# A change to a kernel

A Trainium2 kernel in raw Bass. Each change is traced through the code before it is run; then its result is given, and at the end why.

## The inputs

The reference program's inputs, by name, type and shape:

~~~text
x: float32 [32, 128, 512]
ctx_2048: float32 [32, 128, 512]
mask_BxS2_bk0: bool [32, 128]
L0_ffn_w1: float32 [2048, 512]
L0_ffn_b1: float32 [2048]
L0_ffn_ln_g: float32 [2048]
L0_ffn_ln_b: float32 [2048]
L0_ffn_w2: float32 [512, 2048]
L0_ffn_b2: float32 [512]
~~~

## The kernel

This version passes the check below.

~~~python
from contextlib import ExitStack
import numpy as np
import concourse.bass as bass
from concourse import mybir
ALU = mybir.AluOpType
ACT = mybir.ActivationFunctionType
F32 = mybir.dt.float32
BF16 = mybir.dt.bfloat16
F16 = mybir.dt.float16
U8 = mybir.dt.uint8
I16 = mybir.dt.int16
AX_X = mybir.AxisListType.X
P = 128
EPS = 1e-5
CLIP = 1e-5
QMAX = 127.0
MASKED = 1e30
FLOOR = 2.0 ** 93
HALF_OFFSET = 1536.0
ROUND = 1.5 * 2.0 ** 23
MAGIC = ROUND + float(0x6600)
G = 4
TURN_BEFORE_SUMS = (-2, -2)
Q1_BEFORE_SUMS = (-5, -5)
SUMS_BEFORE_TURN = (0, 1, 0, 1)
SUMS_BEFORE_Q1 = (4, 3, 4, 3)
Q1_BEFORE_TURN = (-3, -4, -4, -3)
TURN_BEFORE_Q1 = (2, 2, 3, 3)
READ_BEFORE_SCORES = (-3, -2, -2, -2)
SCORES_BEFORE_READ = (1, 1, 2, 1)
SQUARE_BEFORE_VARIANCE = (-3, -2, -3, -3)
VARIANCE_BEFORE_SQUARE = (2, 2, 2, 1)
def build(nc, x_in, xT_in, ctx_in, ctxT_in, mask_in, w1T_in, b1_in, g_in, b_in, w2T_in, b2_in, out):
    NT, _, D = x_in.shape
    FF = w1T_in.shape[1]
    DC = D // P
    FC = FF // P
    HALF = FF // 2
    CH = 512
    SCALE = float(D) ** -0.5
    WN = D * FF
    BW = FF // P
    XR = 16
    HR = 8
    PART_OF_ROW = (0, 1, 2, 0, 1, 0)
    ROWS = len(PART_OF_ROW)
    assert NT % G == 0 and D == CH and FF == 4 * CH and DC == 4
    with ExitStack() as stack:
        def sb(name, shape, dt=F32):
            return stack.enter_context(nc.sbuf_tensor(name, shape, dt))
        def sem(name):
            return stack.enter_context(nc.semaphore(name))
        w1q = sb("w1q", [P, DC, FF], BF16)
        w2q = sb("w2q", [P, FC, D], BF16)
        gain = sb("gain", [P, FF])
        beta = sb("beta", [P, FF])
        b2bc = sb("b2bc", [P, D])
        rows = sb("rows", [ROWS, FF], BF16)
        braw = sb("braw", [P, BW])
        bpart = sb("bpart", [P, 3, BW], BF16)
        ident = sb("ident", [P, P])
        ident_b = sb("ident_b", [P, P], BF16)
        ident_h = sb("ident_h", [P, P], F16)
        ones = sb("ones", [P, P])
        ones_b = sb("ones_b", [1, P], BF16)
        c_less = sb("c_less", [P, 1])
        c_round = sb("c_round", [P, 1])
        c_neghalf = sb("c_neghalf", [P, 2])
        wsum = sb("wsum", [P, 2, 4])
        wtot = sb("wtot", [P, 2])
        wmean = sb("wmean", [P, 2])
        wscale = sb("wscale", [P, 2])
        w_z = sb("w_z", [P, 1])
        w_out = sb("w_out", [P, 1])
        xs = sb("xs", [P, XR, D])
        ctx = sb("ctx", [P, 2, D])
        ctxT = sb("ctxT", [P, 4, DC, P])
        mask = sb("mask", [1, 2, G, P], U8)
        maskb = sb("maskb", [1, 2, G, P], BF16)
        xT = sb("xT", [P, 2, DC, P])
        score = sb("score", [P, 4, P + 1])
        prob = sb("prob", [P, 4, P + 1])
        probT = sb("probT", [P, 2, P])
        csum = sb("csum", [P, 2, 2, P])
        xc = sb("xc", [P, 3, D])
        q1T = sb("q1T", [P, 4, D], BF16)
        brows = sb("brows", [ROWS, 4, P], BF16)
        hid = sb("hid", [P, HR, FF])
        q2T = sb("q2T", [P, 2, FF], BF16)
        junk = sb("junk", [P, FF], BF16)
        w1raw = hid[:, 0:4, :]
        w2raw = hid[:, 4:8, :]
        def col(name, n=1):
            return sb(name, [P, NT] if n == 1 else [P, NT, n])
        st1 = col("st1", 6); mv1 = col("mv1", 2); pv1 = col("pv1"); nm1 = col("nm1"); rs1 = col("rs1")
        nmax = col("nmax"); nbias = col("nbias"); psum_p = col("psum_p"); rsum = col("rsum")
        st2 = col("st2", 6); mv2 = col("mv2", 2); pv2 = col("pv2"); rho = col("rho")
        am1 = col("am1"); c1 = col("c1"); rc1 = col("rc1"); kq1 = col("kq1"); zs = col("zs")
        rc1_r = col("rc1_r")
        bcols = sb("bcols", [P, NT, ROWS], BF16)
        gsum = col("gsum"); nmu = col("nmu"); vsum = col("vsum"); ve = col("ve"); rstd = col("rstd")
        ysum = col("ysum"); pk = col("pk"); kap = col("kap")
        am2 = col("am2"); c2 = col("c2"); rc2 = col("rc2"); kq2 = col("kq2"); inv2 = col("inv2")
        z_ps = [stack.enter_context(nc.psum_tensor(f"z{h}", [P, HALF], F32)) for h in range(2)]
        ba = stack.enter_context(nc.psum_tensor("ba", [P, CH], F32))
        bb = stack.enter_context(nc.psum_tensor("bb", [P, CH], F32))
        acc = [stack.enter_context(nc.psum_tensor(f"acc{i}", [P, CH], F32)) for i in range(2)]
        probT_ps = ba[:, 0:P]
        csum_ps = ba[:, 0:2 * P]
        q1T_ps = ba[:, 0:D // 2].bitcast(F16)
        brows_ps = ba[0:ROWS, 384:384 + P // 2].bitcast(BF16)
        score_ps = bb[:, 0:P]
        read_ps = bb[:, :]
        tot_ps = acc[1][:, 0:2]
        s_x = [sem(f"x_landed{i}") for i in range(XR)]
        s_out = [sem(f"out_stored{i}") for i in range(XR)]
        s_ctx = [sem(f"ctx_landed{i}") for i in range(2)]
        s_ctxT = [sem(f"ctxT_landed{i}") for i in range(4)]
        s_xT = [sem(f"xT_landed{i}") for i in range(2)]
        s_mask = [sem(f"mask_landed{i}") for i in range(2)]
        s_w1 = [sem(f"w1_landed{c}") for c in range(4)]
        s_w2 = [sem(f"w2_landed{c}") for c in range(4)]
        s_gain = sem("gain_landed"); s_beta = sem("beta_landed"); s_b2 = sem("b2_landed")
        s_braw = sem("b1_landed"); s_rows = sem("b1_rows_laid")
        s_const = sem("constants_set"); s_ident = sem("identities_set")
        s_bsplit = sem("b1_split_steps")
        s_wsum = [sem(f"weight_sums{k}") for k in range(2)]
        s_wtot = [sem(f"weight_total{k}") for k in range(2)]
        s_wall = [sem(f"weight_sum_all{k}") for k in range(2)]
        s_wmean = [sem(f"weight_mean{k}") for k in range(2)]
        s_wsc = [sem(f"weight_scale{k}") for k in range(2)]
        s_wfac = [sem(f"weight_factor{k}") for k in range(2)]
        s_w1q = [sem(f"w1_quantised{q}") for q in range(4)]
        s_w2q = [sem(f"w2_quantised{c}") for c in range(4)]
        s_st1 = sem("x_stats"); s_mv1 = sem("x_mean_var"); s_pv1 = sem("x_var_eps"); s_rs1 = sem("x_rstd")
        s_maskb = sem("mask_bias_ready")
        s_score = sem("scores_ready"); s_centred = sem("scores_centred")
        s_nmax = sem("row_max"); s_nb = sem("softmax_bias"); s_prob = sem("probs_ready")
        s_rsum = sem("prob_sum_inverse"); s_pTp = sem("probs_transposed"); s_turn = sem("turned_ready"); s_csp = sem("column_sums_made"); s_csum = sem("column_sums")
        s_read = sem("readout_ready"); s_x1 = sem("x1_ready"); s_st2 = sem("x1_stats"); s_mv2 = sem("x1_mean_var")
        s_pv2 = sem("x1_var_eps"); s_rho = sem("rho_ready"); s_xc = sem("x1_centred"); s_x1b = sem("x1_plus_b2")
        s_am1 = sem("x1_absmax"); s_c1 = sem("q1_clip"); s_rc1 = sem("q1_inverse"); s_kq1 = sem("q1_scale")
        s_zs = sem("z_scale"); s_bsp = sem("b1_factor_parts"); s_q1 = sem("q1_ready")
        s_q1Tp = sem("q1_transposed"); s_q1T = sem("q1T_ready"); s_brow = sem("b1_rows_ready")
        s_gelu = sem("gelu_ready"); s_nmu = sem("gelu_mean")
        s_var = sem("gelu_var_sum"); s_ve = sem("gelu_var_eps"); s_rstd = sem("gelu_rstd")
        s_u = sem("gained"); s_l = sem("normed"); s_am2 = sem("norm_absmax"); s_sq = sem("norm_square_sum")
        s_pk = sem("norm_power"); s_kap = sem("kappa_ready"); s_c2 = sem("q2_clip"); s_rc2 = sem("q2_inverse")
        s_kq2 = sem("q2_scale"); s_inv2 = sem("out_scale");
        s_o = sem("out_ready")
        s_z = [sem(f"z_ready{h}") for h in range(2)]
        s_silu = [sem(f"silu_ready{h}") for h in range(2)]
        s_q2 = sem("q2_ready"); s_q2T = sem("q2T_ready")
        s_q2Tp = [sem(f"q2_transposed{i}") for i in range(2)]
        s_acc = [sem(f"acc_ready{h}") for h in range(2)]
        block = stack.enter_context(nc.Block())
        def wait(eng, semaphore, value):
            if value > 0:
                eng.wait_ge(semaphore, value)
        def on(t, operation, *more):
            if 0 <= t < NT:
                operation(t, *more)
        def landed(t, ring):
            return 16 * (t // ring + 1)
        def q1_of(t):
            return xc[:, t % 3, :].bitcast(F16).rearrange("p (n h) -> p n h", h=2)
        def q2_of(t):
            return hid[:, t % HR, 0:HALF].bitcast(I16)
        def q2T_of(t):
            return q2T[:, t % 2, :].rearrange("p (c t) -> p c t", t=P)
        def half(h):
            return slice(h * HALF, (h + 1) * HALF)
        @block.sync
        def _(sp):
            def load_x(t):
                if t >= XR:
                    sp.wait_ge(s_out[t % XR], landed(t - XR, XR))
                sp.dma_start(xs[:, t % XR, :], x_in[t, :, :]).then_inc(s_x[t % XR], 16)
            def load_xT(t):
                wait(sp, s_score, t - 1)
                sp.dma_start(xT[:, t % 2, :, :], xT_in[t, :, :, :]).then_inc(s_xT[t % 2], 16)
            def load_ctxT(t):
                wait(sp, s_score, t - 3)
                wait(sp, s_csp, t // 2 - 1)
                sp.dma_start(ctxT[:, t % 4, :, :], ctxT_in[t, :, :, :]).then_inc(s_ctxT[t % 4], 16)
            def load_ctx(t):
                wait(sp, s_read, t - 1)
                sp.dma_start(ctx[:, t % 2, :], ctx_in[t, :, :]).then_inc(s_ctx[t % 2], 16)
            def load_mask(g):
                wait(sp, s_maskb, g - 1)
                sp.dma_start(mask[:, g % 2, :, :], mask_in[g, :, :, :]).then_inc(s_mask[g % 2], 16)
            def load_w1(c):
                sp.dma_start(w1raw[:, c, :], w1T_in[c * P:(c + 1) * P, :]).then_inc(s_w1[c], 16)
            def load_w2(c):
                sp.dma_start(w2raw[:, c, :].rearrange("p (c d) -> p c d", d=D),
                             w2T_in[c * CH:(c + 1) * CH, :].rearrange("(c p) d -> p c d", p=P)).then_inc(s_w2[c], 16)
            def transpose_q2(t):
                sp.wait_ge(s_q2, t + 1)
                wait(sp, s_acc[1], t - 1)
                sp.dma_start(q2T_of(t).bitcast(I16), q2_of(t), transpose=True).then_inc(s_q2Tp[t % 2], 16)
            def store(t):
                sp.wait_ge(s_o, t + 1)
                sp.dma_start(out[t, :, :], xs[:, t % XR, :]).then_inc(s_out[t % XR], 16)
            def load_b1():
                sp.dma_start(braw[:, :], b1_in.rearrange("o (p j) -> (o p) j", j=BW)).then_inc(s_braw, 16)
            def load_b2():
                sp.dma_start(b2bc[:, :], b2_in.to_broadcast((P, D))).then_inc(s_b2, 16)
            def load_gain():
                sp.dma_start(gain[:, :], g_in.to_broadcast((P, FF))).then_inc(s_gain, 16)
            def load_beta():
                sp.dma_start(beta[:, :], b_in.to_broadcast((P, FF))).then_inc(s_beta, 16)
            def lay_b1_rows():
                for r, k in enumerate(PART_OF_ROW):
                    sp.wait_ge(s_bsplit, 6)
                    sp.dma_start(rows[r:r + 1, :], bpart[:, k, :]).then_inc(s_rows, 16)
            load_w1(2)
            load_w1(1)
            load_w1(3)
            load_w1(0)
            load_ctxT(0)
            load_mask(0)
            load_x(0)
            load_ctxT(1)
            load_x(1)
            load_x(2)
            load_xT(0)
            load_xT(1)
            load_b1()
            load_ctxT(2)
            load_x(3)
            load_w2(0)
            load_x(4)
            load_x(5)
            load_xT(2)
            load_mask(1)
            load_ctx(0)
            load_ctxT(3)
            load_b2()
            load_xT(3)
            load_ctx(1)
            load_w2(2)
            load_ctxT(4)
            load_x(6)
            load_xT(4)
            load_ctx(2)
            load_ctxT(5)
            load_w2(3)
            load_ctx(3)
            load_xT(5)
            load_w2(1)
            lay_b1_rows()
            load_gain()
            load_ctx(4)
            load_x(7)
            load_beta()
            load_x(8)
            for g in range(NT // G + 5):
                t = G * g
                on(t - 5, transpose_q2)
                on(t + 6, load_ctxT)
                on(t + 7, load_ctxT)
                on(t + 6, load_xT)
                on(t + 8, load_ctxT)
                if g + 2 < NT // G:
                    load_mask(g + 2)
                on(t - 7, store)
                on(t + 7, load_xT)
                on(t + 8, load_xT)
                on(t + 5, load_ctx)
                on(t - 6, store)
                on(t + 9, load_x)
                on(t + 6, load_ctx)
                on(t + 7, load_ctx)
                on(t + 9, load_ctxT)
                on(t - 4, transpose_q2)
                on(t - 5, store)
                on(t - 3, transpose_q2)
                on(t + 10, load_x)
                on(t + 11, load_x)
                on(t + 9, load_xT)
                on(t - 2, transpose_q2)
                on(t + 8, load_ctx)
                on(t - 4, store)
                on(t + 12, load_x)
            for i in range(XR):
                sp.wait_ge(s_out[i], 16 * (NT // XR))
        @block.tensor
        def _(pe):
            def weight_total(k):
                pe.wait_ge(s_const, 1)
                pe.wait_ge(s_wtot[k], 1)
                pe.matmul(tot_ps[:, k:k + 1], ones[:, :], wtot[:, k:k + 1], start=True, stop=True).then_inc(s_wall[k], 1)
            def scores(t):
                wait(pe, s_x1, t + READ_BEFORE_SCORES[t % G] + 1)
                wait(pe, s_centred, t)
                pe.wait_ge(s_maskb, t // G + 1)
                pe.matmul(score_ps, ones_b[:, :], maskb[:, t // G % 2, t % G, :], start=True, stop=False)
                pe.wait_ge(s_ctxT[t % 4], landed(t, 4))
                pe.wait_ge(s_xT[t % 2], landed(t, 2))
                for c in range(DC):
                    mm = pe.matmul(score_ps, xT[:, t % 2, c, :], ctxT[:, t % 4, c, :], start=False, stop=(c == DC - 1))
                mm.then_inc(s_score, 1)
            def column_sums(t):
                if t == 0:
                    pe.wait_ge(s_const, 1)
                wait(pe, s_csum, t // 2)
                wait(pe, s_turn, min(t + TURN_BEFORE_SUMS[t % G // 2], NT - 1) + 1)
                wait(pe, s_q1T, min(t + Q1_BEFORE_SUMS[t % G // 2], NT - 1) + 1)
                pe.wait_ge(s_ctxT[t % 4], landed(t, 4))
                pe.wait_ge(s_ctxT[t % 4 + 1], landed(t, 4))
                for c in range(DC):
                    mm = pe.matmul(csum_ps, ones[:, :], ctxT[:, t % 4:t % 4 + 2, c, :], start=(c == 0), stop=(c == DC - 1))
                mm.then_inc(s_csp, 1)
            def turn_probs(t):
                if t == 0:
                    pe.wait_ge(s_ident, 2)
                wait(pe, s_turn, t)
                wait(pe, s_csum, (min(t + SUMS_BEFORE_TURN[t % G], NT - 2) + 2) // 2)
                wait(pe, s_q1T, min(t + Q1_BEFORE_TURN[t % G], NT - 1) + 1)
                pe.wait_ge(s_prob, t + 1)
                pe.transpose(probT_ps, prob[:, t % 4, 0:P], ident[:, :]).then_inc(s_pTp, 1)
            def readout(t):
                pe.wait_ge(s_centred, min(t + SCORES_BEFORE_READ[t % G], NT - 1) + 1)
                wait(pe, s_x1, t)
                pe.wait_ge(s_ctx[t % 2], landed(t, 2))
                pe.wait_ge(s_turn, t + 1)
                pe.matmul(read_ps, probT[:, t % 2, :], ctx[:, t % 2, :], start=True, stop=True).then_inc(s_read, 1)
            def transpose_q1(t):
                wait(pe, s_q1T, t)
                if t == 0:
                    pe.wait_ge(s_ident, 3)
                wait(pe, s_turn, min(t + TURN_BEFORE_Q1[t % G], NT - 1) + 1)
                wait(pe, s_csum, (min(t + SUMS_BEFORE_Q1[t % G], NT - 2) + 2) // 2)
                pe.wait_ge(s_q1, t + 1)
                q1 = q1_of(t)
                for c in range(DC):
                    pe.transpose(q1T_ps[:, c * P:(c + 1) * P], q1[:, c * P:(c + 1) * P, 0], ident_h[:, :])
                pe.wait_ge(s_bsp, 4 * (t // 2 + 1))
                pe.transpose(brows_ps, bcols[:, t, :], ident_b[:, :]).then_inc(s_q1Tp, 1)
            def first_product(t, h):
                if t == 0:
                    pe.wait_ge(s_rows, 16 * ROWS)
                    pe.wait_ge(s_w1q[2 * h], 3)
                    pe.wait_ge(s_w1q[2 * h + 1], 3)
                wait(pe, s_silu[h], t)
                pe.wait_ge(s_brow, t + 1)
                pe.wait_ge(s_q1T, t + 1)
                for c in range(2):
                    f0 = h * HALF + c * CH
                    pe.matmul(z_ps[h][:, c * CH:(c + 1) * CH], brows[:, t % 4, :], rows[:, f0:f0 + CH],
                              start=True, stop=False)
                for k in range(DC):
                    for c in range(2):
                        f0 = h * HALF + c * CH
                        mm = pe.matmul(z_ps[h][:, c * CH:(c + 1) * CH], q1T[:, t % 4, k * P:(k + 1) * P],
                                       w1q[:, k, f0:f0 + CH], start=False, stop=(k == DC - 1))
                mm.then_inc(s_z[h], 1)
            def second_product(t, h):
                if t == 0:
                    for c in range(4):
                        pe.wait_ge(s_w2q[c], 3)
                    pe.wait_ge(s_wmean[1], 1)
                if h == 0:
                    wait(pe, s_o, t - 1)
                pe.wait_ge(s_q2T, t + 1)
                for c in range(h * FC // 2, (h + 1) * FC // 2):
                    mm = pe.matmul(acc[t % 2][:, :], q2T[:, t % 2, c * P:(c + 1) * P], w2q[:, c, :],
                                   start=(c == 0), stop=(c == FC - 1))
                mm.then_inc(s_acc[h], 1)
            for g in range(-5, NT // G + 5):
                t = G * g
                on(t + 2, readout)
                on(t + 3, turn_probs)
                on(t - 8, second_product, 1)
                on(t, first_product, 1)
                on(t + 3, readout)
                on(t + 1, transpose_q1)
                on(t, first_product, 0)
                on(t - 7, second_product, 0)
                on(t - 7, second_product, 1)
                on(t + 5, scores)
                on(t + 4, turn_probs)
                on(t - 6, second_product, 0)
                if g == 0:
                    weight_total(1)
                on(t + 4, readout)
                on(t + 1, first_product, 1)
                on(t - 6, second_product, 1)
                on(t + 6, column_sums)
                on(t + 6, scores)
                on(t - 5, second_product, 0)
                if g == -3:
                    weight_total(0)
                on(t + 5, turn_probs)
                on(t - 5, second_product, 1)
                on(t + 2, transpose_q1)
                on(t + 1, first_product, 0)
                on(t + 5, readout)
                on(t + 6, turn_probs)
                on(t + 2, first_product, 1)
                on(t + 3, transpose_q1)
                on(t + 2, first_product, 0)
                on(t + 7, scores)
                on(t + 8, column_sums)
                on(t + 3, first_product, 1)
                on(t + 8, scores)
                on(t + 3, first_product, 0)
                on(t - 4, second_product, 0)
                on(t + 4, transpose_q1)
        @block.scalar
        def _(act):
            def weight_sum(raw, k, landed_sem, c):
                act.wait_ge(landed_sem[c], 16)
                unread = w2q[:, 8 * k + 2 * c:8 * k + 2 * c + 4, :].rearrange("p a d -> p (a d)")
                act.activation(unread, raw[:, c, :], ACT.Abs, accum_out=wsum[:, k, c:c + 1]).then_inc(s_wsum[k], 1)
            def round_w1(q):
                act.wait_ge(s_wsc[0], 1)
                ww = w1raw[:, :, q * CH:(q + 1) * CH]
                act.activation(ww, ww, ACT.Identity, bias=c_round[:, 0:1], scale=wscale[:, 0:1]).then_inc(s_w1q[q], 1)
            def exp_scores(t):
                act.wait_ge(s_nb, t + 1)
                wait(act, s_pTp, t - 3)
                act.activation(prob[:, t % 4, :], score[:, t % 4, :], ACT.Exp, bias=nbias[:, t:t + 1],
                               scale=rs1[:, t:t + 1], accum_out=psum_p[:, t:t + 1]).then_inc(s_prob, 1)
            def copy_sums(t):
                act.wait_ge(s_csp, t // 2 + 1)
                wait(act, s_centred, t - 2)
                act.activation(csum[:, t // 2 % 2, :, :].rearrange("p a b -> p (a b)"), csum_ps, ACT.Copy).then_inc(s_csum, 1)
            def copy_probT(t):
                act.wait_ge(s_pTp, t + 1)
                wait(act, s_read, t - 1)
                act.activation(probT[:, t % 2, :], probT_ps, ACT.Copy).then_inc(s_turn, 1)
            def copy_q1T(t):
                act.wait_ge(s_q1Tp, t + 1)
                wait(act, s_z[0], t - 3)
                wait(act, s_z[1], t - 3)
                act.activation(brows[:, t % 4, :], brows_ps, ACT.Copy).then_inc(s_brow, 1)
                act.activation(q1T[:, t % 4, :], q1T_ps, ACT.Identity, bias=c_less[:, 0:1]).then_inc(s_q1T, 1)
            def silu(t, h):
                act.wait_ge(s_z[h], t + 1)
                act.wait_ge(s_zs, t + 1)
                if t < 4:
                    for q in range(4):
                        act.wait_ge(s_w1q[q], 3)
                elif t < 8:
                    for c in range(4):
                        act.wait_ge(s_w2q[c], 3)
                if t >= HR:
                    act.wait_ge(s_q2Tp[t % 2], landed(t - HR, 2))
                act.activation(hid[:, t % HR, half(h)], z_ps[h][:, :], ACT.Silu, scale=zs[:, t:t + 1]).then_inc(s_silu[h], 1)
            def gelu(t):
                act.wait_ge(s_silu[0], t + 1)
                act.wait_ge(s_silu[1], t + 1)
                hh = hid[:, t % HR, :]
                act.activation(hh, hh, ACT.Gelu, accum_out=gsum[:, t:t + 1]).then_inc(s_gelu, 1)
            def variance(t):
                act.wait_ge(s_gelu, t + 1)
                wait(act, s_var, t)
                wait(act, s_sq, t + SQUARE_BEFORE_VARIANCE[t % G] + 1)
                act.activation(junk[:, :], hid[:, t % HR, :], ACT.Square, bias=gsum[:, t:t + 1], scale=-float(FF),
                               accum_out=vsum[:, t:t + 1]).then_inc(s_var, 1)
            def square_l(t):
                act.wait_ge(s_l, t + 1)
                wait(act, s_sq, t)
                act.wait_ge(s_var, min(t + VARIANCE_BEFORE_SQUARE[t % G], NT - 1) + 1)
                act.activation(junk[:, :], hid[:, t % HR, :], ACT.Square, accum_out=ysum[:, t:t + 1]).then_inc(s_sq, 1)
            act.wait_ge(s_const, 1)
            for g in range(-5, NT // G + 5):
                t = G * g
                on(t - 13, silu, 1)
                if g == 0:
                    round_w1(3)
                on(t - 9, copy_probT)
                on(t - 14, variance)
                on(t - 13, silu, 0)
                on(t - 16, square_l)
                on(t - 11, copy_q1T)
                on(t - 12, silu, 1)
                on(t - 12, silu, 0)
                on(t - 13, gelu)
                if g == 2:
                    round_w1(2)
                on(t - 8, copy_probT)
                if g == 2:
                    round_w1(0)
                on(t - 13, variance)
                on(t - 12, gelu)
                on(t - 15, square_l)
                on(t - 7, exp_scores)
                on(t - 6, copy_sums)
                on(t - 12, variance)
                on(t - 14, square_l)
                on(t - 7, copy_probT)
                on(t - 6, exp_scores)
                if g == 2:
                    weight_sum(w2raw, 1, s_w2, 0)
                on(t - 11, silu, 1)
                on(t - 10, copy_q1T)
                on(t - 11, silu, 0)
                on(t - 6, copy_probT)
                on(t - 13, square_l)
                on(t - 10, silu, 1)
                if g == 2:
                    weight_sum(w2raw, 1, s_w2, 2)
                if g == -5:
                    weight_sum(w1raw, 0, s_w1, 2)
                if g == -4:
                    weight_sum(w1raw, 0, s_w1, 0)
                on(t - 9, copy_q1T)
                on(t - 10, silu, 0)
                on(t - 11, gelu)
                on(t - 4, copy_sums)
                on(t - 11, variance)
                on(t - 10, gelu)
                on(t - 5, exp_scores)
                on(t - 8, copy_q1T)
                on(t - 4, exp_scores)
        @block.gpsimd
        def _(pool):
            pool.memset(ident[:, :], 0.0).then_inc(s_ident, 1)
            pool.wait_ge(s_ident, 1)
            pool.affine_select(out=ident[:, :], in_=ident[:, :], compare_op=ALU.not_equal, fill=1.0, base=0,
                               pattern=[[-1, P]], channel_multiplier=1).then_inc(s_ident, 1)
            for constant, value in ((c_less, -HALF_OFFSET), (c_round, ROUND), (c_neghalf, -0.5), (ones, 1.0)):
                pool.memset(constant[:, :], value)
            pool.memset(score[:, :, P:P + 1], -FLOOR)
            pool.memset(ones_b[:, :], 1.0).then_inc(s_const, 1)
            def mask_bias(g):
                if g == 0:
                    pool.wait_ge(s_const, 1)
                pool.wait_ge(s_mask[g % 2], landed(g, 2))
                wait(pool, s_score, G * (g - 1))
                pool.tensor_scalar(maskb[:, g % 2, :, :], mask[:, g % 2, :, :], MASKED, -MASKED,
                                   ALU.mult, ALU.add).then_inc(s_maskb, 1)
            def x_rstd(t):
                two = slice(t, t + 2)
                pool.wait_ge(s_mv1, t + 2)
                pool.tensor_scalar(pv1[:, two], mv1[:, two, 1], 1.0 / SCALE ** 2, EPS / SCALE ** 2,
                                   ALU.mult, ALU.add).then_inc(s_pv1, 1)
                pool.tensor_scalar(nm1[:, two], mv1[:, two, 0], -1.0, 0.0, ALU.mult, ALU.add).then_inc(s_pv1, 1)
                pool.wait_ge(s_pv1, t + 2)
                pool.tensor_tensor(rs1[:, two], pv1[:, two], c_neghalf[:, :], ALU.pow).then_inc(s_rs1, 2)
            def centre_x1(t):
                pool.wait_ge(s_mv2, t + 1)
                pool.tensor_scalar(pv2[:, t:t + 1], mv2[:, t, 1:2], 1.0 + EPS, EPS * EPS, ALU.mult, ALU.add).then_inc(s_pv2, 1)
                wait(pool, s_q1Tp, t - 2)
                pool.tensor_scalar(xc[:, t % 3, :], xs[:, t % XR, :], mv2[:, t, 0:1], 1.0,
                                   ALU.subtract, ALU.mult).then_inc(s_xc, 1)
                pool.wait_ge(s_pv2, t + 1)
                pool.tensor_tensor(rho[:, t:t + 1], pv2[:, t:t + 1], c_neghalf[:, 0:1], ALU.pow).then_inc(s_rho, 1)
            def add_b2(t):
                if t == 0:
                    pool.wait_ge(s_b2, 16)
                pool.wait_ge(s_xc, t + 1)
                pool.tensor_tensor(xs[:, t % XR, :], xs[:, t % XR, :], b2bc[:, :], ALU.add).then_inc(s_x1b, 1)
            def round_q1(t):
                pool.wait_ge(s_kq1, t + 1)
                pool.tensor_scalar(xc[:, t % 3, :], xc[:, t % 3, :], kq1[:, t:t + 1], MAGIC, ALU.mult, ALU.add).then_inc(s_q1, 1)
            def split_b1_factor(t):
                pool.wait_ge(s_rc1, t + 2)
                two, k = slice(t, t + 2), 2 * t
                v, rest = rc1[:, two], rc1_r[:, two]
                pool.tensor_copy(bcols[:, two, 0:3], v.unsqueeze(2).to_broadcast((P, 2, 3))).then_inc(s_bsp, 1)
                pool.wait_ge(s_bsp, k + 1)
                pool.tensor_tensor(rest, v, bcols[:, two, 0], ALU.subtract).then_inc(s_bsp, 1)
                pool.wait_ge(s_bsp, k + 2)
                pool.tensor_copy(bcols[:, two, 3:5], rest.unsqueeze(2).to_broadcast((P, 2, 2))).then_inc(s_bsp, 1)
                pool.wait_ge(s_bsp, k + 3)
                pool.tensor_tensor(bcols[:, two, 5], rest, bcols[:, two, 3], ALU.subtract).then_inc(s_bsp, 1)
            def z_scale(t):
                if t == 0:
                    pool.wait_ge(s_wfac[0], 1)
                pool.wait_ge(s_c1, t + 1)
                pool.tensor_scalar(zs[:, t:t + 1], c1[:, t:t + 1], w_z[:, 0:1], 1.0, ALU.mult, ALU.mult).then_inc(s_zs, 1)
            def out_scale(t):
                if t == 0:
                    pool.wait_ge(s_wfac[1], 1)
                pool.wait_ge(s_c2, t + 2)
                pool.tensor_scalar(inv2[:, t:t + 2], c2[:, t:t + 2], w_out[:, 0:1], 1.0, ALU.mult, ALU.mult).then_inc(s_inv2, 2)
            def gelu_mean(t):
                pool.wait_ge(s_gelu, t + 1)
                pool.tensor_scalar(nmu[:, t:t + 1], gsum[:, t:t + 1], -1.0 / FF, 0.0,
                                   ALU.mult, ALU.add).then_inc(s_nmu, 1)
            def gelu_rstd(t):
                two = slice(t, t + 2)
                pool.wait_ge(s_var, t + 2)
                pool.tensor_scalar(ve[:, two], vsum[:, two], 1.0 / FF ** 3, EPS, ALU.mult, ALU.add).then_inc(s_ve, 1)
                pool.wait_ge(s_ve, t // 2 + 1)
                pool.tensor_tensor(rstd[:, two], ve[:, two], c_neghalf[:, :], ALU.pow).then_inc(s_rstd, 2)
            def norm_kappa(t):
                two = slice(t, t + 2)
                pool.wait_ge(s_sq, t + 2)
                pool.tensor_scalar(pk[:, two], ysum[:, two], 1.0 / FF, EPS, ALU.mult, ALU.add).then_inc(s_pk, 1)
                pool.wait_ge(s_pk, t // 2 + 1)
                pool.tensor_tensor(kap[:, two], pk[:, two], c_neghalf[:, :], ALU.pow).then_inc(s_kap, 2)
            def round_q2(t):
                pool.wait_ge(s_kq2, t + 1)
                pool.tensor_scalar(q2_of(t), hid[:, t % HR, :], kq2[:, t:t + 1], 1.0, ALU.mult, ALU.mult).then_inc(s_q2, 1)
            for g in range(-5, NT // G + 5):
                t = G * g
                on(t - 15, add_b2)
                on(t - 14, centre_x1)
                on(t - 13, centre_x1)
                on(t - 14, round_q1)
                on(t - 14, add_b2)
                on(t - 17, gelu_mean)
                on(t - 10, x_rstd)
                on(t - 18, gelu_rstd)
                on(t - 14, split_b1_factor)
                on(t - 20, norm_kappa)
                on(t - 13, round_q1)
                on(t - 16, gelu_mean)
                on(t - 12, centre_x1)
                on(t - 13, add_b2)
                on(t - 14, z_scale)
                on(t - 20, round_q2)
                on(t - 12, add_b2)
                on(t - 13, z_scale)
                on(t - 11, centre_x1)
                on(t - 18, norm_kappa)
                on(t - 19, round_q2)
                if 0 <= g + -2 < NT // G:
                    mask_bias(g + -2)
                on(t - 20, out_scale)
                on(t - 12, round_q1)
                on(t - 18, round_q2)
                on(t - 8, x_rstd)
                on(t - 15, gelu_mean)
                on(t - 12, split_b1_factor)
                on(t - 16, gelu_rstd)
                on(t - 14, gelu_mean)
                on(t - 18, out_scale)
                on(t - 12, z_scale)
                on(t - 11, z_scale)
                on(t - 17, round_q2)
                on(t - 11, round_q1)
        @block.vector
        def _(dve):
            dve.wait_ge(s_ident, 2)
            dve.tensor_copy(ident_b[:, :], ident[:, :])
            dve.tensor_copy(ident_h[:, :], ident[:, :]).then_inc(s_ident, 1)
            def split_b1():
                dve.wait_ge(s_braw, 16)
                dve.wait_ge(s_wsc[0], 1)
                dve.tensor_scalar(braw[:, :], braw[:, :], wscale[:, 0:1], QMAX, ALU.mult, ALU.mult).then_inc(s_bsplit, 1)
                dve.wait_ge(s_bsplit, 1)
                dve.tensor_copy(bpart[:, 0, :], braw[:, :]).then_inc(s_bsplit, 1)
                dve.wait_ge(s_bsplit, 2)
                dve.tensor_tensor(braw[:, :], braw[:, :], bpart[:, 0, :], ALU.subtract).then_inc(s_bsplit, 1)
                dve.wait_ge(s_bsplit, 3)
                dve.tensor_copy(bpart[:, 1, :], braw[:, :]).then_inc(s_bsplit, 1)
                dve.wait_ge(s_bsplit, 4)
                dve.tensor_tensor(braw[:, :], braw[:, :], bpart[:, 1, :], ALU.subtract).then_inc(s_bsplit, 1)
                dve.wait_ge(s_bsplit, 5)
                dve.tensor_copy(bpart[:, 2, :], braw[:, :]).then_inc(s_bsplit, 1)
            def weight_sum(raw, k, landed_sem, c):
                dve.wait_ge(landed_sem[c], 16)
                dve.tensor_reduce(wsum[:, k, c:c + 1], raw[:, c, :], AX_X, ALU.add,
                                  apply_absolute_value=True).then_inc(s_wsum[k], 1)
            def weight_sums_total(k):
                dve.wait_ge(s_wsum[k], 4)
                dve.tensor_reduce(wtot[:, k:k + 1], wsum[:, k, :], AX_X, ALU.add).then_inc(s_wtot[k], 1)
            def weight_scale(k):
                dve.wait_ge(s_wall[k], 1)
                dve.tensor_scalar(wmean[:, k:k + 1], tot_ps[:, k:k + 1], 1.0 / WN, CLIP, ALU.mult, ALU.max).then_inc(s_wmean[k], 1)
                dve.wait_ge(s_wmean[k], 1)
                dve.reciprocal(wscale[:, k:k + 1], wmean[:, k:k + 1]).then_inc(s_wsc[k], 1)
                if k == 0:
                    dve.tensor_scalar(w_z[:, :], wmean[:, 0:1], 1.0 / QMAX, None, ALU.mult).then_inc(s_wfac[k], 1)
                else:
                    dve.tensor_scalar(w_out[:, :], wmean[:, 1:2], 1.0 / QMAX, None, ALU.mult).then_inc(s_wfac[k], 1)
            def round_w1(q):
                dve.wait_ge(s_wsc[0], 1)
                ww = w1raw[:, :, q * CH:(q + 1) * CH]
                dve.tensor_scalar(ww, ww, wscale[:, 0:1], ROUND, ALU.mult, ALU.add).then_inc(s_w1q[q], 1)
            def clamp_w1(q):
                cols = slice(q * CH, (q + 1) * CH)
                dve.wait_ge(s_w1q[q], 1)
                dve.tensor_scalar(w1q[:, :, cols], w1raw[:, :, cols], ROUND, -1.0, ALU.subtract, ALU.max).then_inc(s_w1q[q], 1)
                dve.wait_ge(s_w1q[q], 2)
                dve.tensor_scalar(w1q[:, :, cols], w1q[:, :, cols], 1.0, None, ALU.min).then_inc(s_w1q[q], 1)
            def quantise_w2(c):
                dve.wait_ge(s_wsc[1], 1)
                ww, qq = w2raw[:, c, :], w2q[:, 4 * c:4 * c + 4, :].rearrange("p a d -> p (a d)")
                dve.tensor_scalar(ww, ww, wscale[:, 1:2], ROUND, ALU.mult, ALU.add).then_inc(s_w2q[c], 1)
                dve.wait_ge(s_w2q[c], 1)
                dve.tensor_scalar(qq, ww, ROUND, -1.0, ALU.subtract, ALU.max).then_inc(s_w2q[c], 1)
                dve.wait_ge(s_w2q[c], 2)
                dve.tensor_scalar(qq, qq, 1.0, None, ALU.min).then_inc(s_w2q[c], 1)
            def x_stats(t):
                dve.wait_ge(s_x[t % XR], landed(t, XR))
                dve.bn_stats(st1[:, t, :], xs[:, t % XR, :]).then_inc(s_st1, 1)
                dve.wait_ge(s_st1, t + 1)
                dve.bn_aggr(mv1[:, t, :], st1[:, t, :]).then_inc(s_mv1, 1)
            def softmax(t):
                dve.wait_ge(s_score, t + 1)
                dve.wait_ge(s_csum, t // 2 + 1)
                dve.wait_ge(s_pv1, t + 2 - t % 2)
                wait(dve, s_prob, t - 3)
                dve.scalar_tensor_tensor(out=score[:, t % 4, 0:P], in0=csum[:, t // 2 % 2, t % 2, :], scalar=nm1[:, t:t + 1],
                                         in1=score_ps, op0=ALU.mult, op1=ALU.add).then_inc(s_centred, 1)
                dve.wait_ge(s_centred, t + 1)
                dve.tensor_reduce(nmax[:, t:t + 1], score[:, t % 4, :], AX_X, ALU.max, negate=True).then_inc(s_nmax, 1)
                dve.wait_ge(s_nmax, t + 1)
                dve.wait_ge(s_rs1, t + 1)
                dve.tensor_scalar(nbias[:, t:t + 1], nmax[:, t:t + 1], rs1[:, t:t + 1], None, ALU.mult).then_inc(s_nb, 1)
            def prob_sum(t):
                dve.wait_ge(s_prob, t + 1)
                dve.reciprocal(rsum[:, t:t + 1], psum_p[:, t:t + 1]).then_inc(s_rsum, 1)
            def add_readout(t):
                dve.wait_ge(s_read, t + 1)
                dve.wait_ge(s_rsum, t + 1)
                x = xs[:, t % XR, :]
                dve.scalar_tensor_tensor(out=x, in0=read_ps, scalar=rsum[:, t:t + 1], in1=x,
                                         op0=ALU.mult, op1=ALU.add).then_inc(s_x1, 1)
                dve.wait_ge(s_x1, t + 1)
                dve.bn_stats(st2[:, t, :], xs[:, t % XR, :]).then_inc(s_st2, 1)
                dve.wait_ge(s_st2, t + 1)
                dve.bn_aggr(mv2[:, t, :], st2[:, t, :]).then_inc(s_mv2, 1)
            def q1_scales(t):
                dve.wait_ge(s_xc, t + 1)
                dve.tensor_reduce(am1[:, t:t + 1], xc[:, t % 3, :], AX_X, ALU.max,
                                  apply_absolute_value=True).then_inc(s_am1, 1)
                dve.wait_ge(s_am1, t + 1)
                dve.wait_ge(s_rho, t + 1)
                one = slice(t, t + 1)
                dve.tensor_scalar(c1[:, one], am1[:, one], rho[:, one], CLIP, ALU.mult, ALU.max).then_inc(s_c1, 1)
                dve.wait_ge(s_c1, t + 1)
                dve.reciprocal(rc1[:, one], c1[:, one]).then_inc(s_rc1, 1)
                dve.wait_ge(s_rc1, t + 1)
                dve.tensor_scalar(kq1[:, one], rc1[:, one], rho[:, one], QMAX, ALU.mult, ALU.mult).then_inc(s_kq1, 1)
            def gained(t):
                if t == 0:
                    dve.wait_ge(s_gain, 16)
                dve.wait_ge(s_var, t + 1)
                dve.wait_ge(s_nmu, t + 1)
                hh = hid[:, t % HR, :]
                dve.scalar_tensor_tensor(out=hh, in0=hh, scalar=nmu[:, t:t + 1], in1=gain[:, :],
                                         op0=ALU.add, op1=ALU.mult).then_inc(s_u, 1)
            def normed(t):
                if t == 0:
                    dve.wait_ge(s_beta, 16)
                dve.wait_ge(s_u, t + 1)
                dve.wait_ge(s_rstd, t + 1)
                hh = hid[:, t % HR, :]
                dve.scalar_tensor_tensor(out=hh, in0=hh, scalar=rstd[:, t:t + 1], in1=beta[:, :],
                                         op0=ALU.mult, op1=ALU.add).then_inc(s_l, 1)
            def norm_absmax(t):
                dve.wait_ge(s_l, t + 1)
                dve.tensor_reduce(am2[:, t:t + 1], hid[:, t % HR, :], AX_X, ALU.max,
                                  apply_absolute_value=True).then_inc(s_am2, 1)
            def q2_scales(t):
                dve.wait_ge(s_am2, t + 1)
                dve.wait_ge(s_kap, t + 1)
                one = slice(t, t + 1)
                dve.tensor_scalar(c2[:, one], am2[:, one], kap[:, one], CLIP, ALU.mult, ALU.max).then_inc(s_c2, 1)
                dve.wait_ge(s_c2, t + 1)
                dve.reciprocal(rc2[:, one], c2[:, one]).then_inc(s_rc2, 1)
                dve.wait_ge(s_rc2, t + 1)
                dve.tensor_scalar(kq2[:, one], rc2[:, one], kap[:, one], QMAX, ALU.mult, ALU.mult).then_inc(s_kq2, 1)
            def convert_q2T(t):
                dve.wait_ge(s_q2Tp[t % 2], landed(t, 2))
                dve.tensor_copy(q2T[:, t % 2, :], q2T[:, t % 2, :].bitcast(I16)).then_inc(s_q2T, 1)
            def output(t):
                dve.wait_ge(s_acc[1], t + 1)
                dve.wait_ge(s_x1b, t + 1)
                dve.wait_ge(s_inv2, t + 1)
                x = xs[:, t % XR, :]
                dve.scalar_tensor_tensor(out=x, in0=acc[t % 2][:, :], scalar=inv2[:, t:t + 1], in1=x,
                                         op0=ALU.mult, op1=ALU.add).then_inc(s_o, 1)
            for g in range(-5, NT // G + 5):
                t = G * g
                on(t - 17, convert_q2T)
                on(t - 14, normed)
                if g == 2:
                    clamp_w1(0)
                on(t - 13, gained)
                on(t - 18, output)
                on(t - 6, softmax)
                on(t - 13, normed)
                if g == 3:
                    quantise_w2(1)
                on(t - 16, q2_scales)
                if g == -4:
                    weight_sum(w1raw, 0, s_w1, 1)
                on(t - 4, x_stats)
                on(t - 7, prob_sum)
                on(t - 15, norm_absmax)
                if g == 1:
                    weight_scale(0)
                on(t - 6, prob_sum)
                on(t - 15, q2_scales)
                on(t - 7, add_readout)
                if g == 3:
                    quantise_w2(2)
                on(t - 3, x_stats)
                on(t - 17, output)
                on(t - 14, norm_absmax)
                if g == 1:
                    split_b1()
                on(t - 14, q2_scales)
                on(t - 8, q1_scales)
                if g == -3:
                    weight_sums_total(0)
                on(t - 12, gained)
                if g == 1:
                    round_w1(1)
                on(t - 16, convert_q2T)
                on(t - 5, softmax)
                on(t - 7, q1_scales)
                if g == 3:
                    quantise_w2(3)
                on(t - 13, norm_absmax)
                on(t - 2, x_stats)
                on(t - 4, softmax)
                on(t - 13, q2_scales)
                on(t - 15, convert_q2T)
                if g == 1:
                    clamp_w1(3)
                on(t - 11, gained)
                on(t - 12, normed)
                if g == 2:
                    weight_sum(w2raw, 1, s_w2, 3)
                on(t - 5, prob_sum)
                on(t - 6, add_readout)
                if g == 2:
                    weight_sum(w2raw, 1, s_w2, 1)
                on(t - 16, output)
                on(t - 12, norm_absmax)
                if g == 2:
                    weight_sums_total(1)
                on(t - 5, add_readout)
                on(t - 10, gained)
                on(t - 11, normed)
                on(t - 14, convert_q2T)
                if g == 1:
                    clamp_w1(1)
                on(t - 4, prob_sum)
                on(t - 6, q1_scales)
                on(t - 3, softmax)
                on(t - 1, x_stats)
                if g == -5:
                    weight_sum(w1raw, 0, s_w1, 3)
                on(t - 5, q1_scales)
                if g == 2:
                    weight_scale(1)
                if g == 1:
                    clamp_w1(2)
                on(t - 4, add_readout)
                if g == 2:
                    quantise_w2(0)
                on(t - 15, output)
_OUT = ((32, 128, 512), "float32")
def kernel(**inputs):
    import concourse.bacc as _bacc
    from concourse.bass_utils import run_bass_kernel_spmd as _run
    nc = _bacc.Bacc("TRN2", target_bir_lowering=False, num_devices=1)
    ctx = np.asarray(inputs["ctx_2048"])
    B, M, D = ctx.shape
    FF = np.asarray(inputs["L0_ffn_w1"]).shape[0]
    laid = {
        "x": inputs["x"],
        "xT": np.asarray(inputs["x"]).reshape(B, M, D // P, P).transpose(0, 3, 2, 1),
        "ctx": ctx,
        "ctxT": ctx.reshape(B, M, D // P, P).transpose(0, 3, 2, 1),
        "mask": np.asarray(inputs["mask_BxS2_bk0"]).reshape(B // G, 1, G, M),
        "w1T": np.asarray(inputs["L0_ffn_w1"]).T,
        "b1": np.asarray(inputs["L0_ffn_b1"]).reshape(1, FF),
        "g": np.asarray(inputs["L0_ffn_ln_g"]).reshape(1, FF),
        "b": np.asarray(inputs["L0_ffn_ln_b"]).reshape(1, FF),
        "w2T": np.asarray(inputs["L0_ffn_w2"]).T,
        "b2": np.asarray(inputs["L0_ffn_b2"]).reshape(1, D),
    }
    arrays, args = {}, []
    for name, a in laid.items():
        a = np.ascontiguousarray(a)
        arrays[f"in_{name}_dram"] = a
        args.append(nc.dram_tensor(f"in_{name}_dram", a.shape, mybir.dt.from_np(a.dtype), kind="ExternalInput").ap())
    args.append(nc.dram_tensor("out_0_dram", _OUT[0], F32, kind="ExternalOutput").ap())
    build(nc, *args)
    r = _run(nc, [arrays], core_ids=[0])
    return r.results[0]["out_0_dram"]
~~~

## The check

Each version is built for the chip and then run in the instruction-level simulator with its race detector on. The run must end, and the outputs must be finite and agree with the reference within bounds. A version can fail by a data race, a semaphore race, a deadlock, NaN or inf, wrong values, a read of memory that it has not written, or a refusal by the build. The simulator fills memory that was never written with NaN and refuses most reads of bytes that still belong to an earlier tile.

## Change 1, to the kernel above

~~~diff
--- before.py
+++ after.py
@@ -55,14 +55,14 @@
         gain = sb("gain", [P, FF])
         beta = sb("beta", [P, FF])
         b2bc = sb("b2bc", [P, D])
-        rows = sb("rows", [ROWS, FF], BF16)
+        rows = sb("rows", [P, FF], BF16)
         braw = sb("braw", [P, BW])
         bpart = sb("bpart", [P, 3, BW], BF16)
         ident = sb("ident", [P, P])
         ident_b = sb("ident_b", [P, P], BF16)
         ident_h = sb("ident_h", [P, P], F16)
         ones = sb("ones", [P, P])
-        ones_b = sb("ones_b", [1, P], BF16)
+        ones_b = sb("ones_b", [P, P], BF16)
         c_less = sb("c_less", [P, 1])
         c_round = sb("c_round", [P, 1])
         c_neghalf = sb("c_neghalf", [P, 2])
@@ -86,8 +86,10 @@
         q1T = sb("q1T", [P, 4, D], BF16)
         brows = sb("brows", [ROWS, 4, P], BF16)
         hid = sb("hid", [P, HR, FF])
-        q2T = sb("q2T", [P, 2, FF], BF16)
+        q2T = sb("q2T", [P, 2, FF], F16)
         junk = sb("junk", [P, FF], BF16)
+        w2sum = rows[32:33, 0:D].bitcast(F16)
+        less2 = rows[32:33, D:D + P].bitcast(F16)
         w1raw = hid[:, 0:4, :]
         w2raw = hid[:, 4:8, :]
         def col(name, n=1):
@@ -150,7 +152,7 @@
         s_o = sem("out_ready")
         s_z = [sem(f"z_ready{h}") for h in range(2)]
         s_silu = [sem(f"silu_ready{h}") for h in range(2)]
-        s_q2 = sem("q2_ready"); s_q2T = sem("q2T_ready")
+        s_q2 = sem("q2_ready"); s_w2all = sem("w2_sums_made"); s_w2sum = sem("w2_sums"); s_less2 = sem("offset_set")
         s_q2Tp = [sem(f"q2_transposed{i}") for i in range(2)]
         s_acc = [sem(f"acc_ready{h}") for h in range(2)]
         block = stack.enter_context(nc.Block())
@@ -165,7 +167,7 @@
         def q1_of(t):
             return xc[:, t % 3, :].bitcast(F16).rearrange("p (n h) -> p n h", h=2)
         def q2_of(t):
-            return hid[:, t % HR, 0:HALF].bitcast(I16)
+            return hid[:, t % HR, 0:HALF].bitcast(F16)
         def q2T_of(t):
             return q2T[:, t % 2, :].rearrange("p (c t) -> p c t", t=P)
         def half(h):
@@ -197,7 +199,7 @@
             def transpose_q2(t):
                 sp.wait_ge(s_q2, t + 1)
                 wait(sp, s_acc[1], t - 1)
-                sp.dma_start(q2T_of(t).bitcast(I16), q2_of(t), transpose=True).then_inc(s_q2Tp[t % 2], 16)
+                sp.dma_start(q2T_of(t), q2_of(t), transpose=True).then_inc(s_q2Tp[t % 2], 16)
             def store(t):
                 sp.wait_ge(s_o, t + 1)
                 sp.dma_start(out[t, :, :], xs[:, t % XR, :]).then_inc(s_out[t % XR], 16)
@@ -294,7 +296,7 @@
                 wait(pe, s_x1, t + READ_BEFORE_SCORES[t % G] + 1)
                 wait(pe, s_centred, t)
                 pe.wait_ge(s_maskb, t // G + 1)
-                pe.matmul(score_ps, ones_b[:, :], maskb[:, t // G % 2, t % G, :], start=True, stop=False)
+                pe.matmul(score_ps, ones_b[0:1, :], maskb[:, t // G % 2, t % G, :], start=True, stop=False)
                 pe.wait_ge(s_ctxT[t % 4], landed(t, 4))
                 pe.wait_ge(s_xT[t % 2], landed(t, 2))
                 for c in range(DC):
@@ -347,7 +349,7 @@
                 pe.wait_ge(s_q1T, t + 1)
                 for c in range(2):
                     f0 = h * HALF + c * CH
-                    pe.matmul(z_ps[h][:, c * CH:(c + 1) * CH], brows[:, t % 4, :], rows[:, f0:f0 + CH],
+                    pe.matmul(z_ps[h][:, c * CH:(c + 1) * CH], brows[:, t % 4, :], rows[0:ROWS, f0:f0 + CH],
                               start=True, stop=False)
                 for k in range(DC):
                     for c in range(2):
@@ -355,6 +357,12 @@
                         mm = pe.matmul(z_ps[h][:, c * CH:(c + 1) * CH], q1T[:, t % 4, k * P:(k + 1) * P],
                                        w1q[:, k, f0:f0 + CH], start=False, stop=(k == DC - 1))
                 mm.then_inc(s_z[h], 1)
+            def sum_w2():
+                for c in range(4):
+                    pe.wait_ge(s_w2q[c], 3)
+                for c in range(FC):
+                    mm = pe.matmul(acc[0][:, :], ones_b[:, :], w2q[:, c, :], start=(c == 0), stop=(c == FC - 1))
+                mm.then_inc(s_w2all, 1)
             def second_product(t, h):
                 if t == 0:
                     for c in range(4):
@@ -362,14 +370,20 @@
                     pe.wait_ge(s_wmean[1], 1)
                 if h == 0:
                     wait(pe, s_o, t - 1)
-                pe.wait_ge(s_q2T, t + 1)
+                    if t == 0:
+                        pe.wait_ge(s_w2sum, 1)
+                        pe.wait_ge(s_less2, 1)
+                    pe.matmul(acc[t % 2][:, :], less2, w2sum, start=True, stop=False)
+                pe.wait_ge(s_q2Tp[t % 2], landed(t, 2))
                 for c in range(h * FC // 2, (h + 1) * FC // 2):
                     mm = pe.matmul(acc[t % 2][:, :], q2T[:, t % 2, c * P:(c + 1) * P], w2q[:, c, :],
-                                   start=(c == 0), stop=(c == FC - 1))
+                                   start=False, stop=(c == FC - 1))
                 mm.then_inc(s_acc[h], 1)
             for g in range(-5, NT // G + 5):
                 t = G * g
                 on(t + 2, readout)
+                if g == 1:
+                    sum_w2()
                 on(t + 3, turn_probs)
                 on(t - 8, second_product, 1)
                 on(t, first_product, 1)
@@ -453,6 +467,9 @@
                 act.wait_ge(s_silu[1], t + 1)
                 hh = hid[:, t % HR, :]
                 act.activation(hh, hh, ACT.Gelu, accum_out=gsum[:, t:t + 1]).then_inc(s_gelu, 1)
+            def copy_w2sum():
+                act.wait_ge(s_w2all, 1)
+                act.activation(w2sum, acc[0][32:33, :], ACT.Copy).then_inc(s_w2sum, 1)
             def variance(t):
                 act.wait_ge(s_gelu, t + 1)
                 wait(act, s_var, t)
@@ -499,6 +516,8 @@
                 on(t - 11, silu, 0)
                 on(t - 6, copy_probT)
                 on(t - 13, square_l)
+                if g == 4:
+                    copy_w2sum()
                 on(t - 10, silu, 1)
                 if g == 2:
                     weight_sum(w2raw, 1, s_w2, 2)
@@ -595,7 +614,7 @@
                 pool.tensor_tensor(kap[:, two], pk[:, two], c_neghalf[:, :], ALU.pow).then_inc(s_kap, 2)
             def round_q2(t):
                 pool.wait_ge(s_kq2, t + 1)
-                pool.tensor_scalar(q2_of(t), hid[:, t % HR, :], kq2[:, t:t + 1], 1.0, ALU.mult, ALU.mult).then_inc(s_q2, 1)
+                pool.tensor_scalar(q2_of(t), hid[:, t % HR, :], kq2[:, t:t + 1], HALF_OFFSET, ALU.mult, ALU.add).then_inc(s_q2, 1)
             for g in range(-5, NT // G + 5):
                 t = G * g
                 on(t - 15, add_b2)
@@ -639,6 +658,7 @@
             dve.wait_ge(s_ident, 2)
             dve.tensor_copy(ident_b[:, :], ident[:, :])
             dve.tensor_copy(ident_h[:, :], ident[:, :]).then_inc(s_ident, 1)
+            dve.memset(less2, -HALF_OFFSET).then_inc(s_less2, 1)
             def split_b1():
                 dve.wait_ge(s_braw, 16)
                 dve.wait_ge(s_wsc[0], 1)
@@ -758,9 +778,6 @@
                 dve.reciprocal(rc2[:, one], c2[:, one]).then_inc(s_rc2, 1)
                 dve.wait_ge(s_rc2, t + 1)
                 dve.tensor_scalar(kq2[:, one], rc2[:, one], kap[:, one], QMAX, ALU.mult, ALU.mult).then_inc(s_kq2, 1)
-            def convert_q2T(t):
-                dve.wait_ge(s_q2Tp[t % 2], landed(t, 2))
-                dve.tensor_copy(q2T[:, t % 2, :], q2T[:, t % 2, :].bitcast(I16)).then_inc(s_q2T, 1)
             def output(t):
                 dve.wait_ge(s_acc[1], t + 1)
                 dve.wait_ge(s_x1b, t + 1)
@@ -770,7 +787,6 @@
                                          op0=ALU.mult, op1=ALU.add).then_inc(s_o, 1)
             for g in range(-5, NT // G + 5):
                 t = G * g
-                on(t - 17, convert_q2T)
                 on(t - 14, normed)
                 if g == 2:
                     clamp_w1(0)
@@ -805,7 +821,6 @@
                 on(t - 12, gained)
                 if g == 1:
                     round_w1(1)
-                on(t - 16, convert_q2T)
                 on(t - 5, softmax)
                 on(t - 7, q1_scales)
                 if g == 3:
@@ -814,7 +829,6 @@
                 on(t - 2, x_stats)
                 on(t - 4, softmax)
                 on(t - 13, q2_scales)
-                on(t - 15, convert_q2T)
                 if g == 1:
                     clamp_w1(3)
                 on(t - 11, gained)
@@ -832,7 +846,6 @@
                 on(t - 5, add_readout)
                 on(t - 10, gained)
                 on(t - 11, normed)
-                on(t - 14, convert_q2T)
                 if g == 1:
                     clamp_w1(1)
                 on(t - 4, prob_sum)
~~~

### Trace

1. The hunks in order.
- `rows` grows to [128, 2048] bf16, `ones_b` to [128, 128].
- `q2T` becomes F16; new views `w2sum` (partition 32 of `rows`, columns 0:512) and `less2` (partition 32, columns 512:640).
- `s_q2T` goes; `s_w2all`, `s_w2sum`, `s_less2` come.
- `q2_of` is viewed as F16; `transpose_q2` drops the I16 bitcast.
- `scores` uses `ones_b[0:1, :]`; `first_product` uses `rows[0:ROWS, ...]`.
- New `sum_w2` on PE writes `acc[0]`, waits on `s_w2q[0..3]`, increments `s_w2all`.
- `second_product` opens with the `less2` × `w2sum` matmul, waits on `s_q2Tp` directly, and uses `start=False` throughout the rest.
- `sum_w2()` is called at PE g == 1, right after `on(t + 2, readout)`.
- New `copy_w2sum` on ACT, called at g == 4.
- `round_q2` adds `HALF_OFFSET`.
- DVE gains `memset(less2, -HALF_OFFSET)` and loses `convert_q2T` and its four calls.

2. Space. `rows` holds 4096 bytes per partition and `ones_b` 256, before and after, since a tensor with few partitions reserves its bytes on all 128. `q2T` stays 2 × 2048 × 2 bytes. No PSUM tensor is added. Nothing grows.

3. Operands. `less2` is [1, 128] and `w2sum` is [1, 512], both starting at partition 32. The Trainium skill, "TensorE: Matmul & The Clock Gate", has the tile row follow the operands' start partition at 0, 32, 64 or 96, and both operands agree at 32. The output is `acc[t % 2][:, :]`, 512 fp32, one bank. `copy_w2sum` reads PSUM partition 32 and writes SBUF partition 32. The DMA transpose stays 2-byte on SP into SBUF. The main matmuls of `second_product` now pair an F16 stationary `q2T` with a BF16 moving `w2q`; the Trainium skill does not say whether the two dtypes may differ, so this stays open as a possible refusal.

4. Who writes the new names first? `less2` is written by the DVE memset at the head of its stream, and read after `pe.wait_ge(s_less2, 1)`. `w2sum` is written by `copy_w2sum` and read after `pe.wait_ge(s_w2sum, 1)`. `lay_b1_rows` writes partitions 0..5 only, and `first_product` now reads only those. `ones_b` is filled whole by `pool.memset(ones_b[:, :], 1.0).then_inc(s_const, 1)`, and PE waited on `s_const` in `weight_total(0)` at g = -3. Every byte read has a writer.

5. Arithmetic. `round_q2` writes q + 1536 with |q| ≤ 127, in 1409..1663, where fp16 spacing is 1, so the conversion rounds to an integer. The sum over f of (q + 1536)·w, less 1536·Σw, gives Σq·w. |Σw| ≤ 2048 is exact in fp16, and 1663 × 2048 is below 2^24. The values would be right.

6. Waits lost with `convert_q2T`. It held `s_q2Tp[t % 2] >= landed(t, 2)`, which now sits in `second_product`. Reuse of the `q2T` slot is still held by `wait(sp, s_acc[1], t - 1)`: tile 2 waits for `s_acc[1] >= 1`, tile 31 for 30. For `acc[0]`: `sum_w2` writes, ACT reads after `s_w2all`, and `second_product(0, 0)` at PE g = 1 (`t - 4` = 0) rewrites after `s_w2sum`. The data order on that bank is complete.

7. Where does `sum_w2` stand in the PE stream? At g = 1, t = 4, the order is `readout(6)`, `sum_w2`, `turn_probs(7)`, `first_product(4, 1)`, `readout(7)`, `transpose_q1(5)`, `first_product(4, 0)`, `scores(9)`, `turn_probs(8)`, `readout(8)`, `first_product(5, 1)`, `column_sums(10)`, `scores(10)`. `sum_w2` opens with `pe.wait_ge(s_w2q[c], 3)` for c = 0..3, so PE issues nothing behind it until all four reach 3. In the passing code these waits came first in `second_product(0, 0)`, near the end of g = 1.

8. When does each `s_w2q[c]` reach 3? Only `quantise_w2(c)` on DVE increments it. `quantise_w2(0)` is at the end of DVE g = 2. At DVE g = 3, t = 12, the order of live calls is:
`clamp` none, `softmax(6)`, `quantise_w2(1)`, `x_stats(8)`, `prob_sum(5)`, `prob_sum(6)`, `add_readout(5)`, `quantise_w2(2)`, `x_stats(9)`, `q1_scales(4)`, `gained(0)`, `softmax(7)`, `q1_scales(5)`, `quantise_w2(3)`.
So `s_w2q[3] = 3` needs everything up to `q1_scales(5)` on DVE.

9. Does any of those need PE work behind `sum_w2`?
- `softmax(6)` needs `s_score >= 7`: `scores(6)` is PE g = 0 (`t + 6`). `s_csum >= 4` needs `copy_sums(6)`, ACT g = 3.
- `add_readout(5)` needs `s_read >= 6`: `readout(5)` is PE g = 0.
- `softmax(7)` needs `s_score >= 8`: `scores(7)`, PE g = 0.
- `gained(0)` needs `s_var >= 1`: `variance(0)` is `t - 12` at ACT g = 3, just after `copy_sums(6)`.
The PE producers named so far all precede `sum_w2`; the ACT stream up to `variance(0)` is next.

10. ACT g = 3, t = 12: `copy_probT(3)`, `copy_q1T(1)`, `silu(0, 1)`, `silu(0, 0)`, `copy_probT(4)`, `gelu(0)`, `exp_scores(5)`, `copy_sums(6)`, `variance(0)`. Their PE producers, `turn_probs(3)`, `(4)`, `transpose_q1(1)`, `first_product(0)` and `column_sums(6)`, are in PE g = 0. This path does not stall. `q1_scales(5)` needs `s_xc >= 6`: `centre_x1(5)` is `t - 11` at Pool g = 4, waiting on `s_q1Tp >= 3` (`transpose_q1(2)`, PE g = 0). Ahead of it on Pool lie `gelu_mean(0)`, `x_rstd(6)`, `z_scale(2)`, `z_scale(3)`, all fed by earlier work. So `quantise_w2(3)` can run, provided PE finishes g = 0: `scores(8)` needs `s_centred >= 8`, that is `softmax(7)`, which precedes it on DVE; `transpose_q1(4)` needs `round_q1(4)` at Pool g = 4 and `s_turn >= 7`. The suspicion of steps 7 and 8 finds no cycle: `s_w2q[3]` does not depend on anything behind `sum_w2`.

11. The second new wait is `pe.wait_ge(s_w2sum, 1)` at the end of PE g = 1. `copy_w2sum` at ACT g = 4, t = 16, follows `silu(5, 1)`, `copy_q1T(6)`, `silu(5, 0)`, `copy_probT(10)`, `square_l(3)`. `copy_probT(10)` needs `turn_probs(10)`, `t + 6` at PE g = 1, ahead of `second_product(0, 0)`. `copy_sums(10)`, `exp_scores(10)`, `transpose_q1(6)` are likewise fed from earlier in g = 1. `square_l(3)` needs `normed(3)`, `t - 13` at DVE g = 4, and `s_var >= 5`, `variance(4)` earlier on ACT. No producer lies behind the wait.

12. Does `sum_w2` read `w2q` safely? ACT's `weight_sum` scribbles on `w2q`, but `quantise_w2` follows it through `s_wsum`, `s_wall`, `s_wsc`. `acc[0]` has no earlier user. One place remains: the row-tile matmul at partition 32 (K = 1) and the following K = 128 matmul write the same bank with only a DMA wait between them. The Trainium skill, "PSUM — Partial Sum Buffer", leaves synchronisation between different row tiles on one bank to software, with the collision measured within one tiling mode; these two differ in mode.

13. Weighing. No deadlock was found, counts and values agree. Open are the mixed F16/BF16 operands and the unsynchronised row-tile write into `acc`, neither certain. The riskiest closed access is the rewrite of `acc[0]`, closed by `pe.wait_ge(s_w2sum, 1)`. The forecast is a pass.

Verdict before the run: it passes the check (chance of passing: 62 in 100).

### Result

The version passed the check.

## Why change 1 passed

A near version failed with a data race:

~~~text
RaceCondition: Serialization hazard (Pool instruction with Q7 core 2 writing SBUF partitions 32-47 then Pool instruction with Q7 core 0 writing SBUF partitions 32-47): the earlier instruction is Pool instruction #12 and engine Pool is only synchronized with Pool instructions through #5 when the current instruction issues; two Q7 cores both reading, or both writing, the same 16 SBUF partitions at the same time can corrupt data and hang the Pool engine (seen on trn2 hardware). Make the Pool engine wait for the earlier instruction's completion before it issues the current one.
Earlier instruction:
[cut]
~~~

From that version to this one:

~~~diff
--- before.py
+++ after.py
@@ -153,5 +153,5 @@
         s_z = [sem(f"z_ready{h}") for h in range(2)]
         s_silu = [sem(f"silu_ready{h}") for h in range(2)]
-        s_q2 = sem("q2_ready"); s_w2all = sem("w2_sums_made"); s_w2sum = sem("w2_sums")
+        s_q2 = sem("q2_ready"); s_w2all = sem("w2_sums_made"); s_w2sum = sem("w2_sums"); s_less2 = sem("offset_set")
         s_q2Tp = [sem(f"q2_transposed{i}") for i in range(2)]
         s_acc = [sem(f"acc_ready{h}") for h in range(2)]
@@ -373,4 +373,5 @@
                     if t == 0:
                         pe.wait_ge(s_w2sum, 1)
+                        pe.wait_ge(s_less2, 1)
                     pe.matmul(acc[t % 2][:, :], less2, w2sum, start=True, stop=False)
                 pe.wait_ge(s_q2Tp[t % 2], landed(t, 2))
@@ -543,5 +544,4 @@
                 pool.memset(constant[:, :], value)
             pool.memset(score[:, :, P:P + 1], -FLOOR)
-            pool.memset(less2, -HALF_OFFSET)
             pool.memset(ones_b[:, :], 1.0).then_inc(s_const, 1)
             def mask_bias(g):
@@ -659,4 +659,5 @@
             dve.tensor_copy(ident_b[:, :], ident[:, :])
             dve.tensor_copy(ident_h[:, :], ident[:, :]).then_inc(s_ident, 1)
+            dve.memset(less2, -HALF_OFFSET).then_inc(s_less2, 1)
             def split_b1():
                 dve.wait_ge(s_braw, 16)
~~~

The riskiest new write is the fill of `less2`, the view `rows[32:33, D:D + P]`, which starts at partition 32. This version has `dve.memset(less2, -HALF_OFFSET).then_inc(s_less2, 1)`, read only after `pe.wait_ge(s_less2, 1)`.

The near version put `pool.memset(less2, -HALF_OFFSET)` between `pool.memset(score[:, :, P:P + 1], -FLOOR)` and the `ones_b` memset, with no wait. The deciding rule comes from the message: two Q7 cores writing the same 16 partitions need a Pool wait between them. Cores are counted from the operand's start partition, so core 0 writes `less2` at partition 32, while in a memset starting at partition 0 core 2 writes 32-47. The current instruction is the `less2` memset, the only Pool instruction that starts at partition 32; instruction #12 is an earlier Pool write that starts at partition 0, likely the `score` memset. The Trainium skill, "GPSIMD Engine Reference", states that consecutive Pool instructions are no barrier between cores; the hazard is real on trn2. The remaining unwaited Pool memsets all start at partition 0, so each 16 partitions keep one core.

The other risk was the placement of `sum_w2` at PE g == 1. Its wait on `s_w2q[3]` needs `quantise_w2(3)`, whose DVE predecessors `softmax(7)` and `q1_scales(5)` are fed from PE g = 0. The rewrite of `acc[0]` is held by `pe.wait_ge(s_w2sum, 1)`.

The trace in hindsight. Steps 7 to 11 decided it; step 4 named the DVE writer of `less2` without saying why the engine matters.

Step 7 holds: in the passing code PE first waited on `s_w2q` in `second_product(0, 0)`, the last call but one of g = 1. Step 11 holds, since `transpose_q1(6)` precedes the wait in PE g = 1; its list omits, among others, `copy_q1T(5)`, `silu(4, h)` and `exp_scores(9)`, also fed from before the wait. Step 12, "only a DMA wait between them", holds.

The result settles that the build accepts F16 with BF16 operands and that the detector accepts the partition-32 matmul into `acc`; on the chip both are not run.

To carry over. When a change adds a constant that starts at a partition other than 0, check which engine fills it: on Pool it changes which Q7 core writes those partitions, and needs a wait or an explicit drain against the unwaited Pool instructions around it in which another Q7 core writes the same 16 partitions.
